# A change to a kernel

A Trainium2 kernel in raw Bass. Each change is traced through the code before it is run; then its result is given, and at the end why.

## The inputs

From the reference program:

~~~python
kernel_name = 'mk_seq_preln_d2_jaxref_r8_31c526'
~~~

The reference program's inputs, by name, type and shape:

~~~text
L0_attn_x: float32 [2, 1024, 128]
L0_attn_Wq: float32 [128, 128]
L0_attn_bq: float32 [128]
L0_attn_Wk: float32 [128, 128]
L0_attn_bk: float32 [128]
L0_attn_Wv: float32 [128, 128]
L0_attn_bv: float32 [128]
L0_attn_Wo: float32 [128, 128]
L0_attn_bo: float32 [128]
L0_ffn_w_gate: float32 [352, 128]
L0_ffn_w_up: float32 [352, 128]
L0_ffn_w_down: float32 [128, 352]
L1_attn_log_A: float32 [128, 32]
L1_attn_B_w: float32 [32, 128]
L1_attn_B_b: float32 [32]
L1_attn_C_w: float32 [32, 128]
L1_attn_C_b: float32 [32]
L1_attn_D_skip: float32 [128]
L1_attn_dt_w: float32 [128, 128]
L1_attn_dt_b: float32 [128]
L1_ffn_gate_w: float32 [128, 8]
L1_ffn_w1: float32 [8, 128, 512]
L1_ffn_b1: float32 [8, 512]
L1_ffn_w2: float32 [8, 512, 128]
L1_ffn_b2: float32 [8, 128]
~~~

## The kernel

This version passes the check below. Parts that the changes do not touch are left out, as marked.

~~~python
from contextlib import ExitStack
import numpy as np
import concourse.bass as bass
from concourse import mybir
F32 = mybir.dt.float32
BF16 = mybir.dt.bfloat16
F32R = mybir.dt.float32r
I32 = mybir.dt.int32
ALU = mybir.AluOpType
ACT = mybir.ActivationFunctionType
AX = mybir.AxisListType
P = 128
BATCH = 2
SEQ = 1024
TOKENS = BATCH * SEQ
D = 128
TILES = TOKENS // P
BANK = 512
CHUNKS = TOKENS // BANK
EPS = 1e-5
HEADS = 16
HD = D // HEADS
QUAD = 4
PASSES = BATCH * HEADS // QUAD
QC = QUAD * HD
KT = SEQ // P
PARTS = 3
PAIRED = ((0, 2), (0, 0), (0, 1), (1, 0), (1, 1), (2, 0))
COPIES = tuple(tuple(slice(r[0], r[-1] + 1, r[1] - r[0] if len(r) > 1 else 1) for r in
                     ([n for n, pair in enumerate(PAIRED) if pair[kind] == part] for part in range(PARTS))) for kind in range(2))
# ... lines 31 to 35 left out
STEPS = 2 * KT
MAX_TILES = 2
PASS_TILES = QUAD * KT
# ... lines 39 to 52 left out
EXPERTS = 8
HIDDEN = 512
HT = HIDDEN // P
UNITS = EXPERTS * CHUNKS
# ... lines 57 to 61 left out
def build_kernel(nc, i, out):
    ctx = ExitStack()
    def sb(name, shape, dt=F32):
        return ctx.enter_context(nc.sbuf_tensor(name, shape, dt))
    def sem(name):
        return ctx.enter_context(nc.semaphore(name))
    with ctx:
        ps = ctx.enter_context(nc.psum_tensor("ps", [P, 8, BANK], F32))
# ... lines 70 to 76 left out
        none_b = sb("none_b", [P, 2], BF16)
# ... lines 78 to 93 left out
        ssm_t = sb("ssm_t", [P, 3, D])
        b1t = sb("b1t", [P, EXPERTS * (HT + 1)])
        first = sb("first", [P, EXPERTS])
        phase = ExitStack()
        def sb(name, shape, dt=F32):
            return phase.enter_context(nc.sbuf_tensor(name, shape, dt))
        w4 = sb("w4", [P, 4, D])
# ... lines 101 to 107 stand in the diff
        qs, ks = ([pair[n] for pair in stacks] for n in range(2))
        qm, km = ([sb(f"{w}{n}", [P, 2, BANK], BF16) for n in range(SETS)] for w in ("qm", "km"))
        prob = sb("prob", [P, 8, BANK])
# ... lines 111 to 119 stand in the diff
        nmax_k = sb("nmax_k", [P, 2, 2, QUAD, 4])
        nmax_p = sb("nmax_p", [P, 32], BF16)
        nmax_t = sb("nmax_t", [P, 2, 32], BF16)
        o_sb = sb("o_sb", [P, 2, BANK])
        late = v[:].rearrange("p a k c -> p (a k c)")
        den = sb("den", [P, BATCH, HEADS * SEQ // P])
        rden = sq[:].rearrange("p (b t) c -> p b (t c)", b=BATCH)
# ... lines 127 to 148 left out
        dtb = sb("dtb", [P, 2, KT, D])
        dtxt = sb("dtxt", [P, BATCH, KT, D])
        bt = sb("bt", [P, BATCH, KT, NSTATE])
# ... lines 152 to 158 left out
        term = sb("term", [P, CHUNKS, BANK])
# ... lines 160 to 168 left out
        over("over_bt", BATCH * KT * NSTATE)
# ... lines 170 to 176 left out
        q_dram = nc.dram_tensor("q_dram", (PASSES, 2, len(PAIRED), QC, BANK), BF16, kind="Internal").ap()
        k_dram = nc.dram_tensor("k_dram", (PASSES, 2, len(PAIRED), QC, BANK), BF16, kind="Internal").ap()
        o_dram = nc.dram_tensor("o_dram", (PASSES, P, SEQ), F32, kind="Internal").ap()
        c_dram = nc.dram_tensor("c_dram", (EXPERTS, TOKENS), F32, kind="Internal").ap()
        s_dram = nc.dram_tensor("s_dram", (BATCH, NSTATE, SEQ), F32, kind="Internal").ap()
        r_dram = nc.dram_tensor("r_dram", (BATCH, HEADS, SEQ), F32, kind="Internal").ap()
        s_x = [sem(f"s_x{n}") for n in range(2)]
        s_w = sem("s_w")
        s_const = sem("s_const")
        s_centred = sem("s_centred")
        s_squared = sem("s_squared")
        s_var = sem("s_var")
        s_rstd = sem("s_rstd")
        s_normed = sem("s_normed")
        s_turned = sem("s_turned")
        s_xt = sem("s_xt")
        s_v1 = sem("s_v1")
        s_p1 = sem("s_p1")
# ... lines 195 to 201 stand in the diff
        s_part2 = sem("s_part2")
        s_part3 = sem("s_part3")
# ... lines 204 to 209 stand in the diff
        s_qk = [sem(f"s_qk{n}") for n in range(SETS)]
        s_qm = [sem(f"s_qm{n}") for n in range(SETS)]
        s_score = sem("s_score")
        s_max = sem("s_max")
        s_nmax = sem("s_nmax")
        s_nrow = [sem(f"s_nrow{n}") for n in range(2)]
        s_prow = [sem(f"s_prow{n}") for n in range(2)]
# ... lines 217 to 298 left out
        count = {"dve": 0, "pool": 0}
        def dve_step(ins):
            count["dve"] += 1
            ins.then_inc(s_v1, 1)
            nc.vector.wait_ge(s_v1, count["dve"])
        def pool_step(ins):
            count["pool"] += 1
            ins.then_inc(s_p1, 1)
            nc.gpsimd.wait_ge(s_p1, count["pool"])
        def bc(ap2, n):
            return ap2.unsqueeze(2).to_broadcast([ap2.shape[0], ap2.shape[1], n])
        PIECES = ((0, 0), (0, 1), (1, 1), (1, 0), (2, 0), (2, 1), (3, 0), (3, 1))
        def part(u, n):
            return parts[:, u, n] if u < 6 else num_b[:, (PARTS * (u - 6) + n) * BANK:(PARTS * (u - 6) + n + 1) * BANK]
# ... lines 313 to 316 left out
        def copies_of(u, part, group):
            c, kind = PIECES[u]
            dst = (q_dram, k_dram)[kind][4 * (c // 2) + group, c % 2, COPIES[kind][part]]
            src = part_rows(u, slice(QC * group, QC * (group + 1)))[:, part].unsqueeze(1)
            return dst.rearrange("n c t -> c n t"), src.to_broadcast([QC, dst.shape[0], BANK])
        def copy_to(u, copy, groups):
            c, kind = PIECES[u]
            dst = (q_dram, k_dram)[kind][4 * (c // 2) + groups.start:4 * (c // 2) + groups.stop, c % 2, copy]
            return dst, part_rows(u, slice(QC * groups.start, QC * groups.stop))[:, PAIRED[copy][kind]]
# ... lines 326 to 335 left out
        def unit_of(m):
            return FIRST_UNITS[m] if m < len(FIRST_UNITS) else divmod(m, CHUNKS)
# ... lines 338 to 348 left out
        def norm_dve_a(k, h, between=None):
            a, b = h * TILES // 2, (h + 1) * TILES // 2
            dve_step(nc.vector.tensor_reduce(stat[:, 0, a:b], x[:, a:b, :], AX.X, ALU.add))
# ... lines 352 to 355 left out
            nc.vector.scalar_tensor_tensor(xc[:, a:b, :], bc(stat[:, 0, a:b], D), -1.0 / D, x[:, a:b, :],
                                           ALU.mult, ALU.add).then_inc(s_centred, 1)
        def norm_dve_var(k, h):
            a, b = h * TILES // 2, (h + 1) * TILES // 2
            nc.vector.wait_ge(s_squared, 2 * k + h + 1 - 2 * (k >= 2))
            nc.vector.tensor_reduce(stat[:, 2, a:b], sq[:, a:b, :], AX.X, ALU.add).then_inc(s_var, 1)
        def norm_dve_scale(k, h):
# ... lines 363 to 366 left out
            nc.vector.tensor_tensor(xc[:, a:b, :], xc[:, a:b, :], bc(stat[:, 3, a:b], D),
                                    ALU.mult).then_inc(s_normed, 1)
        def norm_dve_mean(k, h):
            a, b = h * TILES // 2, (h + 1) * TILES // 2
            dve_step(nc.vector.tensor_reduce(stat[:, 0, a:b], x[:, a:b, :], AX.X, ALU.add))
            nc.vector.tensor_scalar(stat[:, 1, a:b], stat[:, 0, a:b], -1.0 / D, None, ALU.mult).then_inc(s_centred, 1)
# ... lines 373 to 381 left out
        def spread_act(k, h):
# ... lines 383 to 387 left out
            for t in range(a, b):
                ins = nc.scalar.activation(sq[:, t, :], x[:, t, :], ACT.Square, bias=stat[:, 1, t:t + 1],
                                           accum_out=stat[:, 2, t:t + 1])
            ins.then_inc(s_var, 1)
        def scale_act(k, h):
# ... lines 393 to 396 left out
            for t in range(a, b):
                ins = nc.scalar.activation(xc[:, t, :], x[:, t, :], ACT.Identity, scale=stat[:, 3, t:t + 1],
                                           bias=stat[:, 0, t:t + 1])
            ins.then_inc(s_normed, 1)
        def norm_pool(k, h):
# ... lines 402 to 406 left out
            pool_step(nc.gpsimd.tensor_scalar(stat[:, 3, a:b], stat[:, 2, a:b], 1.0 / D, EPS, ALU.mult, ALU.add))
            ins = nc.gpsimd.tensor_tensor(stat[:, 3, a:b], stat[:, 3, a:b], expo[:, a:b], ALU.pow)
            if (k, h) in ((1, 1), (2, 0)):
                pool_step(ins)
                ins = nc.gpsimd.tensor_tensor(stat[:, 0, a:b], stat[:, 1, a:b], stat[:, 3, a:b], ALU.mult)
            ins.then_inc(s_rstd, 1)
        def turn_pe(k, g, bank=None):
            bank = g if bank is None else bank
# ... lines 415 to 417 left out
            for j in range(4):
                mm = nc.tensor.transpose(ps[:, bank, j * P:(j + 1) * P], xc[:, 4 * g + j, :], ident[:])
            mm.then_inc(s_turned, 1)
        def turn_act(k, g, bank=None):
            bank = g if bank is None else bank
# ... lines 423 to 427 left out
            nc.scalar.activation(xt[:, g * BANK:(g + 1) * BANK], ps[:, bank, :], ACT.Copy).then_inc(s_xt, 1)
# ... lines 429 to 434 left out
        def quant(n, src, dst, ready, free=None, scaled=None, rounded=None, before_last=None):
# ... lines 436 to 442 left out
            dve_step(nc.vector.tensor_scalar(blk[:, 1], blk[:, 0], 1.0 / 6.0, 1e-12, ALU.mult, ALU.max))
            dve_step(nc.vector.reciprocal(blk[:, 2], blk[:, 1]))
            dve_step(nc.vector.scalar_tensor_tensor(blocks(q), blocks(src), -BELOW, bc(blk[:, 2], QB), ALU.mult, ALU.mult))
# ... lines 446 to 448 left out
                                             ALU.bitwise_and, ALU.bitwise_or))
            dve_step(nc.vector.scalar_tensor_tensor(q, e, HALF_STEP, q, ALU.add, ALU.add))
            if rounded:
                rounded()
            dve_step(nc.vector.scalar_tensor_tensor(q, e, HALF_STEP, q, ALU.add, ALU.subtract))
            if before_last:
                before_last()
# ... lines 456 to 463 stand in the diff
        HEAD_LOADS = 16 * 2 * 2
        STORES = 16 * PARTS
        @block.sync
        def _(sp):
            xv = i["L0_attn_x"].rearrange("b (t p) c -> p (b t) c", p=P)
            for h in range(2):
                sp.dma_start(x[:, 8 * h:8 * h + 8, :], xv[:, 8 * h:8 * h + 8, :]).then_inc(s_x[h], 16)
            sp.dma_start(ident[:], i["ident"]).then_inc(s_w, 16)
# ... lines 472 to 483 stand in the diff
                    src = i["L0_ffn_w_" + w]
                    sp.dma_start(wf[:, 3 * n * D:(3 * n + 2) * D].rearrange("p (t c) -> p t c", c=D),
                                 src[0:2 * P].rearrange("(t p) c -> p t c", p=P)).then_inc(s_wf, 16)
                    sp.dma_start(wf[0:FFN - 2 * P, (3 * n + 2) * D:(3 * n + 3) * D], src[2 * P:FFN]).then_inc(s_wf, 16)
                sp.dma_start(wf[:, 6 * D:WF], i["L0_ffn_w_down"]).then_inc(s_wf, 16)
            def load_scan_weights():
                col = lambda name: i["L1_attn_" + name].rearrange("(p o) -> p o", o=1)
# ... lines 491 to 493 left out
                for n in range(4):
                    rows = slice(NSTATE * n, NSTATE * (n + 1))
                    for m, w in enumerate("BC"):
# ... lines 497 to 505 left out
                for j in range(QUAD):
                    sp.dma_start(wo_late[32 * j:32 * j + HD], wt[STORED[1].stop + HD * j:STORED[1].stop + HD * (j + 1), 5, :]).then_inc(s_wo, 16)
            def store_part(u, part, group=0):
                sp.wait_ge((s_part1, s_part2, s_part3)[part], u + 1)
                sp.dma_start(*copies_of(u, part, group)).then_inc(s_parts_out[u], 16)
            def store_group(group):
                for u in range(CHUNKS):
                    for part in range(PARTS):
                        store_part(u, part, group)
            def group_stored(group):
                for u in range(CHUNKS):
                    sp.wait_ge(s_parts_out[u], STORES * (group + 1))
# ... lines 518 to 524 left out
            def load(it, p):
                for f in range(2):
                    load_stack(qs[p], q_dram, it, f, s_qk[p])
                    load_stack(ks[p], k_dram, it, f, s_qk[p])
# ... lines 529 to 536 left out
            for u, part in ((0, 0), (1, 0), (0, 1), (2, 0), (0, 2), (1, 1), (1, 2)):
                store_part(u, part)
# ... lines 539 to 543 left out
            load_stack(ks[0], k_dram, 0, 0, s_first)
            store_part(2, 2)
            for part in range(PARTS):
                store_part(3, part)
            sp.wait_ge(s_parts_out[2], STORES)
            load_stack(ks[0], k_dram, 0, 1, s_first)
            sp.wait_ge(s_parts_out[3], STORES)
            load_stack(qs[0], q_dram, 0, 1, s_second_half)
            store_group(1)
            store_maxima(0, 0, 0)
            group_stored(1)
            load_heads(1, 1, 0)
# ... lines 556 to 566 stand in the diff
                if more:
                    store_out(it, 0)
                if more:
                    store_maxima(it + 1, (p + 1) % SETS, 0)
                if meanwhile:
# ... lines 572 to 577 stand in the diff
            def load_out(b):
                sp.wait_ge(s_o_out[0], 16 * (4 * b + 4 - b + 1))
                sp.wait_ge(s_o_out[1], 16 * (4 * b + 4 - b + 1))
                rows = o_dram[4 * b:4 * b + 4 - b].rearrange("q (h r) t -> (q h) r t", r=32)
                sp.dma_start(den[STORED[b], b], rows[:, HD]).then_inc(s_od[b], 16)
                sp.dma_start(num[STORED[b], b * SEQ:(b + 1) * SEQ], rows[:, 0:HD]).then_inc(s_num, 16)
            def load_denominators(b):
# ... lines 585 to 587 left out
                sp.wait_ge(s_od[b], 32)
                sp.dma_start(rden[STORED[b], b], r_dram[b, 0:heads].unsqueeze(1).to_broadcast([heads, HD, SEQ])).then_inc(s_num, 16)
                sp.wait_ge(s_num, 32 * (b + 1))
                sp.sem_inc(s_ready, 1)
            def load_stored():
                load_out(1)
                load_denominators(1)
# ... lines 595 to 602 stand in the diff
            for it in range(PASSES):
                one_pass(it, it % SETS, it < PASSES - 1, it + SETS if it + SETS < PASSES else None,
                         {0: second_load, 1: second_batch, 2: load_ffn_weights, 3: load_scan_weights,
                          4: lambda: load_out(0), 5: lambda: load_denominators(0), 7: load_stored}.get(it))
            def load_expert(e, p):
                sp.dma_start(w12[p][:, 0], i["L1_ffn_w1"][bass.ds(e, 1)].rearrange("o c h -> c (o h)")).then_inc(s_w12[p], 16)
                sp.dma_start(w12[p][:, 1].rearrange("p (t c) -> p t c", c=D),
                             i["L1_ffn_w2"][bass.ds(e, 1)].rearrange("o (t p) c -> p (o t) c", p=P)).then_inc(s_w12[p], 16)
            def load_gate(e, p):
                sp.dma_start(gate[:, p], c_dram[bass.ds(e, 1)].to_broadcast([P, TOKENS])).then_inc(s_gate[p], 16)
# ... lines 613 to 618 left out
            def load_c(m):
                if m >= RING:
                    sp.wait_ge(s_hc, m - RING + 1)
                b, n = divmod(m, NSTATE)
                sp.dma_start(cbr[:, m % RING], s_dram[b, n:n + 1].to_broadcast([P, SEQ])).then_inc(s_c[m % RING], 16)
# ... lines 624 to 640 left out
            def load_half_gate(e, b):
                w = slice(b * SEQ, (b + 1) * SEQ)
                sp.dma_start(gate[:, e % 2, w], c_dram[e:e + 1, w].to_broadcast([P, SEQ])).then_inc(s_gate[e % 2], 16)
# ... lines 644 to 664 left out
            for c in range(CHUNKS):
                sp.wait_ge(s_final, c + 1)
                sp.dma_start(ov[:, 4 * c:4 * c + 4], x[:, 4 * c:4 * c + 4]).then_inc(s_out, 16)
            sp.wait_ge(s_out, 16 * CHUNKS)
        @block.gpsimd
        def _(pool):
            nc.gpsimd.memset(zero[:], 0.0)
            nc.gpsimd.memset(none_b[:], 0.0)
            nc.gpsimd.memset(wo_late[:], 0.0)
            nc.gpsimd.memset(ks[0][:], 1.0).then_inc(s_set[0], 1)
# ... lines 675 to 679 left out
            for n in range(SETS):
                ins = nc.gpsimd.memset(vq[n][:], 1.0)
            pool_step(ins)
            def third_part(u):
                b = u % 2
                pool.wait_ge(s_rest, u + 1)
                pool.wait_ge(s_part2, u + 1)
                nc.gpsimd.tensor_tensor(part(u, 2), rest[:, b], part(u, 1), ALU.subtract).then_inc(s_part3, 1)
            for u in range(2 * CHUNKS):
                b = u % 2
# ... lines 690 to 696 stand in the diff
                    third_part(u)
            def values(it, p):
                nc.gpsimd.tensor_copy(vq[p][:, :, :, 0:HD], v[:, bass.ds(it, 1)].rearrange(
                    "p o k (h d) -> p (o k) h d", d=HD)).then_inc(s_vq, 1)
            def store_maxima(it, p, half):
                pool.wait_ge(s_nmax, 2 * it + half + 1)
                for z in range(4):
                    pool.dma_start(maxima_rows(p, half, 1, z), nmax_t[32 * z + 16:32 * z + 32, half, :]).then_inc(s_prow[half], 16)
            def store_piece(u):
                pool.wait_ge(s_part1, u + 1)
# ... lines 707 to 710 left out
            pool.wait_ge(s_v, 4)
            for p in range(SETS):
                values(p, p)
            for n in range(1, SETS):
                nc.gpsimd.memset(ks[n][:], 1.0).then_inc(s_set[n], 1)
            store_maxima(0, 0, 0)
            for it in range(PASSES):
                if it < 2:
                    store_piece(CHUNKS + 2 * it)
                store_maxima(it, it % SETS, 1)
                if it < 2:
                    store_piece(CHUNKS + 2 * it + 1)
                if it + 1 < PASSES:
                    store_maxima(it + 1, (it + 1) % SETS, 0)
                if it + SETS < PASSES:
                    pool.wait_ge(s_pv, STEPS * (it + 1))
                    values(it + SETS, it % SETS)
# ... lines 728 to 731 left out
            def outflow(m):
# ... lines 733 to 736 left out
                nc.gpsimd.tensor_tensor(hc[:, m % RING], hst[:, m % RING], cbr[:, m % RING], ALU.mult).then_inc(s_hc, 1)
            def upper_weights(e):
# ... lines 739 to 742 left out
                nc.gpsimd.tensor_tensor(w12_h[e % 3][:], w12[p], zero[:].unsqueeze(2).to_broadcast([P, 2, HIDDEN]),
                                        ALU.subtract).then_inc(s_w_h, 1)
            def lower_weights(e):
                p = e % 2
                pool.wait_ge(s_w_h, e + 1)
                nc.gpsimd.tensor_tensor(w12_l[e % 3][:], w12[p], w12_h[e % 3][:].bitcast(F32), ALU.subtract).then_inc(s_w_l, 1)
# ... lines 749 to 769 left out
        def _(act):
            for h in range(2):
                norm_act(0, h)
            act.wait_ge(s_wt_ps, 1)
            nc.scalar.activation(wt[:, 0:4, :], ps[:, 4, :], ACT.Copy).then_inc(s_wt, 1)
            nc.scalar.activation(wt[:, 4:6, :], ps[:, 5, 0:2 * D], ACT.Copy).then_inc(s_wt, 1)
            nc.scalar.activation(bperm[:], ps[:, 5, 2 * D:2 * D + 4].rearrange("p (n k) -> p n k", k=2), ACT.Copy).then_inc(s_wt, 1)
# ... lines 777 to 788 stand in the diff
                    turn_act(0, 2)
                    turn_act(0, 3)
                if u % CHUNKS == CHUNKS - 1:
                    second_part(u)
            def one_pass(it, first, earlier, between={}):
                for s in range(STEPS):
                    if s in between:
# ... lines 796 to 805 left out
                    if s == KT:
# ... lines 807 to 809 left out
            def evacuate(it, half):
                act.wait_ge(s_pv, STEPS * it + KT * (half + 1))
                act.wait_ge(s_o_out[half], 16 * (it + 1))
                nc.scalar.activation(o_sb[:, half], ps[:, 7], ACT.Copy).then_inc(s_o, 1)
# ... lines 814 to 819 left out
            def turned_weights():
                act.wait_ge(s_wft_ps, 1)
                nc.scalar.activation(wgu_t[:], ps[:, 1:3, 0:FFN], ACT.Copy).then_inc(s_wft, 1)
                nc.scalar.activation(wd_t[:, 0:2], ps[:, 3, 0:2 * D].rearrange("p (t c) -> p t c", c=D), ACT.Copy).then_inc(s_wft, 1)
                nc.scalar.activation(wd_t[0:FFN - 2 * P, 2], ps[0:FFN - 2 * P, 3, 2 * D:3 * D], ACT.Copy).then_inc(s_wft, 1)
            def turned_x(g, bank):
                act.wait_ge(s_turned, 4 + g + 1)
                act.wait_ge(s_v_ps, 4)
                nc.scalar.activation(xt[:, g * BANK:(g + 1) * BANK], ps[:, bank, :], ACT.Copy).then_inc(s_xt, 1)
# ... lines 829 to 831 left out
            def turned_hidden(g):
                for j in range(3):
# ... lines 834 to 837 left out
                    nc.scalar.activation(hid_t[0:rows, j], ps[0:rows, 4 + j], ACT.Copy).then_inc(s_ht, 1)
            def evacuated(p):
                g, m = divmod(p, 2)
# ... lines 841 to 847 left out
                nc.scalar.activation(gu[:, g % 2, 1, w].rearrange("p (t c) -> p t c", c=FFN), ps[:, 2:4, 0:FFN],
                                     ACT.Copy).then_inc(s_silu, 1)
# ... lines 850 to 879 left out
            def first_parts(b):
                w = slice(b * SEQ, (b + 1) * SEQ)
                act.wait_ge(s_bc, BC_DONE[b])
                nc.scalar.activation(bcp[:, w], bc32[:, 0, w], ACT.Copy).then_inc(s_bp, 1)
# ... lines 884 to 888 left out
            def second_parts(b):
                w = slice(b * SEQ, (b + 1) * SEQ)
                act.wait_ge(s_rest3, b + 1)
                nc.scalar.activation(bcp[64:P, w], bc32[64:P, 0, w], ACT.Copy).then_inc(s_bp2, 1)
            def factors(m):
                b, n = divmod(m, NSTATE)
# ... lines 895 to 898 left out
            def turned_dtx(b, half):
                act.wait_ge(s_dxt_ps, 3 * b + half + 1)
                nc.scalar.activation(dtxt[:, b, 4 * half:4 * half + 4].rearrange("p k c -> p (k c)"), ps[:, 4 + half],
                                     ACT.Copy).then_inc(s_dxt, 1)
            def turned_b(b):
                act.wait_ge(s_dxt_ps, 3 * b + 3)
                nc.scalar.activation(bt[:, b].rearrange("p k n -> p (k n)"), ps[:, BT_BANK[b], 0:KT * NSTATE],
                                     ACT.Copy).then_inc(s_dxt, 1)
            def skipped(b):
                w = slice(b * SEQ, (b + 1) * SEQ)
                act.wait_ge(s_dt, 2 * b + 1)
                nc.scalar.activation(zt[:, w], xt[:, w], ACT.Copy, scale=cols[:, 3:4]).then_inc(s_skip, 1)
            def scaled(m):
                b, n = divmod(m, NSTATE)
# ... lines 913 to 916 left out
                for k in range(KT):
                    ins = nc.scalar.activation(dtb[:, t % 2, k], dtxt[:, b, k], ACT.Copy, scale=bt[:, b, k, n:n + 1])
                    if k % 4 == 3:
                        ins.then_inc(s_dtb, 1)
            act.wait_ge(s_dtw_ps, 1)
            nc.scalar.activation(ssm_t[:], ps[:, 0, 0:3 * D].rearrange("p (t c) -> p t c", c=D), ACT.Copy).then_inc(s_dtw, 1)
            nc.scalar.activation(b1t[:], ps[:, 0, 3 * D:3 * D + EXPERTS * (HT + 1)], ACT.Copy).then_inc(s_dtw, 1)
            nc.scalar.activation(sel_b[:], sel[:], ACT.Copy).then_inc(s_selb, 1)
# ... lines 925 to 958 left out
            def turn_and_round(g):
                turn_act(3, g, 4 + g % 2)
                nc.scalar.activation(xh[:, g * BANK:(g + 1) * BANK], ps[:, 4 + g % 2], ACT.Copy).then_inc(s_xh, 1)
# ... lines 962 to 964 left out
            def turned_gates(b):
                act.wait_ge(s_combt_ps, b + 1)
                nc.scalar.activation(comb_t[:, b * SEQ:(b + 1) * SEQ].rearrange("e (g t) -> e g t", t=BANK), ps[0:EXPERTS, 4:6],
                                     ACT.Copy).then_inc(s_combt, 1)
# ... lines 969 to 996 left out
            def unit(m, halfway=None):
                e, c = unit_of(m)
                act.wait_ge(s_l2, m + 1)
                for h in range(HT):
# ... lines 1001 to 1005 left out
                    if h % 2:
                        act.wait_ge(s_gelu, HT * (m + 1) + h + 1)
                        nc.scalar.activation(act_h[:, m % 2, h - 1:h + 1], act_t[:, m % 2, h - 1:h + 1],
                                             ACT.Copy).then_inc(s_act_h, 1)
# ... lines 1010 to 1018 left out
        def _(dve):
            nc.vector.memset(ps[:, 7], 0.0).then_inc(s_o, 1)
            nc.vector.memset(wf[:], 0.0).then_inc(s_wfz, 1)
            dve.wait_ge(s_x[0], 16)
            norm_dve_a(0, 0)
            dve.wait_ge(s_x[1], 16)
            norm_dve_a(0, 1, between=lambda: norm_dve_var(0, 0))
            norm_dve_scale(0, 0)
# ... lines 1027 to 1045 stand in the diff
                if u >= 2:
# ... lines 1047 to 1061 stand in the diff
                    for n in range(16):
                        u = 16 * half + n
                        qt, kk, pair = n // 4, n % 4 // 2, n % 2
                        dve.wait_ge(s_score, 32 * it + u + 1)
                        if whole:
                            nc.vector.tensor_reduce(nmax[:, half, n:n + 1], ps[:, 2 * pair:2 * pair + 2, :],
                                                    AX.XY, ALU.max, negate=True).then_inc(s_max, 1)
                        else:
# ... lines 1070 to 1083 left out
                    nc.vector.tensor_tensor(low, both, high, ALU.subtract).then_inc(s_mstep, 1)
# ... lines 1085 to 1094 left out
            def add_bias(b):
                for g in (2 * b, 2 * b + 1):
                    ins = nc.vector.tensor_tensor(x[:, 4 * g:4 * g + 4, :], x[:, 4 * g:4 * g + 4, :],
                                                  bo_all[:].unsqueeze(1).to_broadcast([P, 4, D]), ALU.add)
                dve_step(ins)
            def divide(b):
                w = slice(b * SEQ, (b + 1) * SEQ)
                dve.wait_ge(s_ready, b + 1)
                nc.vector.tensor_tensor(num[STORED[b], w], num[STORED[b], w], rden[STORED[b], b], ALU.mult).then_inc(s_att, 1)
            def divide_late(half):
# ... lines 1105 to 1115 left out
                dve_step(nc.vector.tensor_tensor(cells[:, :, 0:HD], cells[:, :, 0:HD], bc(cells[:, :, HD], HD), ALU.mult))
                nc.vector.transpose(late[:, half * BANK:(half + 1) * BANK], turned).then_inc(s_late, 1)
            def attention_out(b):
                for g in (2 * b, 2 * b + 1):
                    dve.wait_ge(s_y, g + 1)
                    nc.vector.tensor_tensor(x[:, 4 * g:4 * g + 4, :], x[:, 4 * g:4 * g + 4, :],
                                            ps[:, 4 * b + g % 2, :].rearrange("p (t c) -> p t c", c=D), ALU.add).then_inc(s_res, 1)
# ... lines 1123 to 1137 left out
            def hidden(g, halfway=None, multiplied=None, **order):
                for m in range(2):
# ... lines 1140 to 1144 left out
                    nc.vector.tensor_tensor(hid[:, g % 2, w], gu[:, g % 2, 0, w], gu[:, g % 2, 1, w],
                                            ALU.mult).then_inc(s_hid, 1)
# ... lines 1147 to 1149 left out
            def down(g):
                dve.wait_ge(s_down, g + 1)
                nc.vector.tensor_tensor(x[:, 4 * g:4 * g + 4, :], x[:, 4 * g:4 * g + 4, :],
                                        ps[:, 7].rearrange("p (t c) -> p t c", c=D), ALU.add).then_inc(s_res, 1)
# ... lines 1154 to 1164 left out
            def bc_projected(c):
                w = slice(c * BANK, (c + 1) * BANK)
                for n in range(1 + c // 2):
                    dve.wait_ge(s_zps, 3 * c + n + 2)
                    nc.vector.tensor_scalar(bc32[:, n, w], ps[:, (B_BANK, C_BANK)[n][c]], cols[:, 1 + n:2 + n], None, ALU.add).then_inc(s_bc, 1)
            def softplus_u(b):
# ... lines 1171 to 1174 left out
                nc.vector.tensor_scalar(grown(b), dt[:, w], 1.0, None, ALU.add).then_inc(s_u, 1)
            def b_rest(b):
                w = slice(b * SEQ, (b + 1) * SEQ)
                dve.wait_ge(s_bp, b + 1)
                nc.vector.tensor_tensor(bc32[64:P, 0, w], bc32[64:P, 0, w], bcp[64:P, w], ALU.subtract).then_inc(s_rest3, 1)
            def softplus_lost(b):
                w = slice(b * SEQ, (b + 1) * SEQ)
                dve.wait_ge(s_u, b + 1)
                nc.vector.scalar_tensor_tensor(dt[:, w], grown(b), 1.0, dt[:, w], ALU.subtract, ALU.subtract).then_inc(s_lost, 1)
                dve.wait_ge(s_lost, b + 1)
            def softplus_dt(b):
                w = slice(b * SEQ, (b + 1) * SEQ)
                dve.wait_ge(s_ln, b + 1)
                dve_step(nc.vector.tensor_tensor(logs(b), logs(b), dt[:, w], ALU.subtract))
                nc.vector.scalar_tensor_tensor(dt[:, w], zt[:, w], 0.0, logs(b), ALU.max, ALU.add).then_inc(s_dt, 1)
            def inflow_factor(b):
                w = slice(b * SEQ, (b + 1) * SEQ)
                dve.wait_ge(s_dt, 2 * b + 1)
                nc.vector.tensor_tensor(dtx[:, w], dt[:, w], xt[:, w], ALU.mult).then_inc(s_dt, 1)
            def b_lost(b):
                w = slice(b * SEQ, (b + 1) * SEQ)
                dve.wait_ge(s_bp2, b + 1)
                nc.vector.tensor_tensor(bcp[96:P, w], bc32[96:P, 0, w], bcp[96:P, w], ALU.subtract).then_inc(s_bp3, 1)
            def inflow(m):
# ... lines 1199 to 1202 left out
                nc.vector.tensor_tensor(inflow_ps(m), dtx[:, b * SEQ:(b + 1) * SEQ].rearrange("p (k t) -> p k t", k=2),
                                        inflow_ps(m), ALU.mult).then_inc(s_dbx, 1)
            def scan(m):
# ... lines 1206 to 1212 left out
                nc.vector.tensor_tensor_scan(hst[:, m % RING], abar[:, m % RING], inflow_ps(m).rearrange("p k t -> p (k t)"),
                                             0.0, ALU.mult, ALU.add).then_inc(s_scan, 1)
            def add_scanned(b):
                dve.wait_ge(s_y3, NSTATE * (b + 1))
                nc.vector.tensor_tensor(x_half(x, b), x_half(x, b), ps[:, 6:8].rearrange("p k t -> p (k t)"),
                                        ALU.add).then_inc(s_res, 1)
# ... lines 1219 to 1225 left out
            nc.vector.tensor_scalar(a_neg[:], a_neg[:], -1.0, None, ALU.mult).then_inc(s_a, 1)
# ... lines 1227 to 1250 left out
            def lower_x(c):
                w = slice(c * BANK, (c + 1) * BANK)
                dve.wait_ge(s_xh, c + 1)
                nc.vector.tensor_tensor(xl[:, w], ps[:, 4 + c % 2], xh[:, w].bitcast(F32), ALU.subtract).then_inc(s_xl, 1)
            def pick_two(b):
                t = slice(8 * b, 8 * b + 8)
                row = lambda n: bc(top[:, n, t], EXPERTS)
                order = first[:].unsqueeze(1).to_broadcast([P, 8, EXPERTS])
# ... lines 1259 to 1261 left out
                for n in range(2):
                    dve_step(nc.vector.tensor_reduce(top[:, n, t], left, AX.X, ALU.max))
                    dve_step(nc.vector.tensor_tensor(key[:, n, t], left, row(n), ALU.is_equal))
                    dve_step(nc.vector.tensor_tensor(key[:, n, t], key[:, n, t], order, ALU.mult))
                    dve_step(nc.vector.tensor_reduce(top[:, 6 + n, t], key[:, n, t], AX.X, ALU.max))
                    dve_step(nc.vector.tensor_tensor(is01[:, n, t], key[:, n, t], row(6 + n), ALU.is_equal))
                    if n == 0:
                        dve_step(nc.vector.scalar_tensor_tensor(comb[:, t], is01[:, 0, t], FAR_BELOW, lg[:, t], ALU.mult, ALU.add))
                        left = comb[:, t]
                nc.vector.tensor_tensor(top[:, 2, t], top[:, 1, t], top[:, 0, t], ALU.subtract).then_inc(s_diff, 1)
            def gates(b):
                t = slice(8 * b, 8 * b + 8)
                dve.wait_ge(s_ediff, b + 1)
                dve_step(nc.vector.tensor_scalar(top[:, 4, t], top[:, 3, t], 1.0, None, ALU.add))
                dve_step(nc.vector.reciprocal(top[:, 4, t], top[:, 4, t]))
                dve_step(nc.vector.tensor_tensor(top[:, 5, t], top[:, 3, t], top[:, 4, t], ALU.mult))
                for n in range(2):
                    ins = nc.vector.tensor_tensor(is01[:, n, t], is01[:, n, t], bc(top[:, 4 + n, t], EXPERTS), ALU.mult)
                dve_step(ins)
                nc.vector.tensor_tensor(comb[:, t], is01[:, 0, t], is01[:, 1, t], ALU.add).then_inc(s_comb, 1)
            for m in range(5, BATCH * NSTATE):
# ... lines 1283 to 1294 left out
                if m == 20:
                    dve_step(nc.vector.tensor_reduce(first[:], tri[:], AX.X, ALU.add))
                    dve_step(nc.vector.tensor_scalar(first[:], first[:], -1.0, float(EXPERTS), ALU.mult, ALU.add))
# ... lines 1298 to 1313 left out
            def second_parts(m):
                for h in (0, 2):
                    dve.wait_ge(s_act_h, 2 * m + h // 2 + 1)
                    nc.vector.tensor_tensor(act_l[:, m % 2, h:h + 2], act_t[:, m % 2, h:h + 2],
                                            act_h[:, m % 2, h:h + 2].bitcast(F32), ALU.subtract).then_inc(s_act_l, 1)
            def combine(m):
# ... lines 1320 to 1325 left out
                if e == EXPERTS - 1:
                    nc.vector.scalar_tensor_tensor(term[:, c], ps[:, 6 + m % 2], shift, gate[:, e % 2, w], ALU.add, ALU.mult).then_inc(s_moe, 1)
                    return
                if e == 0:
                    nc.vector.scalar_tensor_tensor(acc[:, w], ps[:, 6 + m % 2], shift, gate[:, 0, w], ALU.add, ALU.mult).then_inc(s_moe, 1)
                    return
                nc.vector.scalar_tensor_tensor(term[:, 0], ps[:, 6 + m % 2], shift, gate[:, e % 2, w], ALU.add, ALU.mult).then_inc(s_term, 1)
                dve.wait_ge(s_term, sum(unit_of(j)[0] > 0 for j in range(m + 1)))
                nc.vector.tensor_tensor(acc[:, w], acc[:, w], term[:, 0], ALU.add).then_inc(s_moe, 1)
            def add_experts(c):
                dve.wait_ge(s_back, c + 1)
                nc.vector.tensor_tensor(x[:, 4 * c:4 * c + 4, :], x[:, 4 * c:4 * c + 4, :],
                                        ps[:, BACK_BANK[c]].rearrange("p (t c) -> p t c", c=D), ALU.add).then_inc(s_final, 1)
# ... lines 1339 to 1343 left out
            nc.vector.tensor_tensor(hc[:, last % RING], hst[:, last % RING], cbr[:, last % RING], ALU.mult).then_inc(s_hc, 1)
# ... lines 1345 to 1363 left out
            for m in range(6, UNITS):
                second_parts(m)
                combine(m - 1)
            for c in range(2):
                add_experts(c)
            combine(UNITS - 1)
            for c in range(2, CHUNKS):
# ... lines 1371 to 1379 stand in the diff
            for n, (w, order) in enumerate(((0, 0), (0, 1), (1, 0), (1, 1), (2, 2), (3, 2))):
                nc.tensor.matmul(ps[:, 4 + n // 4, (n % 4) * D:(n % 4 + 1) * D], w4[:, w, :],
# ... lines 1382 to 1398 stand in the diff
                mm.then_inc(s_proj, 1)
            def project_values(g):
                pe.wait_ge(s_xt, g + 1)
                for j in range(4):
                    t = 4 * g + j
                    mm = nc.tensor.matmul(ps[:, g, j * P:(j + 1) * P], xt[:, t * P:(t + 1) * P], wt[:, 4, :],
                                          start=True, stop=True)
                mm.then_inc(s_v_ps, 1)
# ... lines 1407 to 1412 stand in the diff
            project_values(1)
            for u in range(CHUNKS, 2 * CHUNKS):
                project_in(u)
            project_values(2)
            project_values(3)
            def score_half(it, p, t, kk):
                half, h, q = t // 16, t % 16 // 4, t % 4
                if kk == 0 and not (isinstance(it, int) and it == 0 and t < 2):
                    pe.wait_ge(s_max, 32 * it + t - 1)
                mm = nc.tensor.matmul(ps[:, 2 * (t % 2) + kk], qs[p][side(h, PROD), half, h // 2, q * P:(q + 1) * P],
                                      ks[p][side(h, PROD), kk, h // 2, :], start=True, stop=True)
# ... lines 1424 to 1433 left out
            def tiles_ahead(it, p, s, more):
                for n in range(MAX_TILES):
                    t = LEAD + MAX_TILES * s + n
                    if t < PASS_TILES:
                        yield it, p, t
                    elif more:
                        yield it + 1, (p + 1) % SETS, t - PASS_TILES
            def one_pass(it, p, first, more, loads=None, between={}):
                for s in range(STEPS):
                    if s in between:
                        between[s]()
                    half, kt = divmod(s, KT)
# ... lines 1446 to 1448 left out
                    if more and LEAD + MAX_TILES * s == PASS_TILES:
# ... lines 1450 to 1453 left out
                    for j in range(QUAD):
# ... lines 1455 to 1457 left out
                        nc.tensor.matmul(ps[:, 4 + (first + n) % 3], ks[p][side(j), kt // 4, j // 2, kt % 4 * P:(kt % 4 + 1) * P],
# ... lines 1459 to 1474 left out
            def products(it, p, s):
                half, kt = divmod(s, KT)
# ... lines 1477 to 1481 left out
                for j in range(QUAD):
                    mm = nc.tensor.matmul(ps[32 * j:32 * j + VW, 7], vq[p][:, kt, j, :], prob[:, (4 * s + j) % 8],
                                          start=(kt == 0), stop=(kt == KT - 1))
                mm.then_inc(s_pv, 1)
            pe.wait_ge(s_first, 16 * 2 * 3)
            pe.wait_ge(s_v, 4)
            for t in range(LEAD):
                if t == PASS_TILES // 2:
# ... lines 1490 to 1495 stand in the diff
                pe.wait_ge(s_att, b + 1)
                if b:
                    pe.wait_ge(s_exp, 4 * STEPS * PASSES)
                    pe.wait_ge(s_wo, 16 * QUAD)
                for g in (2 * b, 2 * b + 1):
                    if b:
                        pe.wait_ge(s_late, g % 2 + 1)
                    for j in range(4):
                        t = 4 * g + j
                        mm = nc.tensor.matmul(ps[:, 4 * b + g % 2, j * P:(j + 1) * P], num[STORED[b], t * P:(t + 1) * P],
                                              wt[STORED[b], 5, :], start=True, stop=not b)
# ... lines 1507 to 1522 left out
            def turn_x(g, bank):
                for j in range(4):
                    mm = nc.tensor.transpose(ps[:, bank, j * P:(j + 1) * P], sq[:, 4 * g + j, :], ident[:])
# ... lines 1526 to 1588 left out
            def project(c):
                pe.wait_ge(s_xt, 8 + c // 2 * 2 + 2)
                for n, bank in enumerate((Z_BANK[c], B_BANK[c], C_BANK[c])):
# ... lines 1592 to 1600 left out
                    nc.tensor.matmul(ps[:, bank], ssm_t[:, n], xt[:, c * BANK:(c + 1) * BANK],
# ... lines 1602 to 1614 left out
            def fill(m):
                b, n = divmod(m, NSTATE)
                if m >= 2:
                    pe.wait_ge(s_scan, m - 1)
                if turned(m):
                    t = turned_before(m)
                    for k in range(KT):
# ... lines 1622 to 1625 left out
                else:
                    pick = sel_b[:, n:n + 1].to_broadcast([P, P])
# ... lines 1628 to 1638 left out
            def turn_b(b):
                if b:
                    pe.wait_ge(s_dxt, 3 * b + 1)
                for k in range(KT):
# ... lines 1643 to 1645 left out
            def clear_total(b):
                if b:
                    pe.wait_ge(s_res, 8 + b)
                for k in range(2):
                    nc.tensor.matmul(ps[:, 6 + k], none_b[:, 0:1].to_broadcast([P, P]), bcp[:, b * SEQ + k * BANK:b * SEQ + (k + 1) * BANK],
                                     start=True, stop=False)
            def total(m):
                b, n = divmod(m, NSTATE)
                pe.wait_ge(s_hc, m + 1)
                if n == 0:
                    clear_total(b)
                    pe.wait_ge(s_skip, b + 1)
                    for k in range(KT):
                        nc.tensor.matmul(ps[:, 6 + k // 4, k % 4 * P:(k % 4 + 1) * P], zt[:, b * SEQ + k * P:b * SEQ + (k + 1) * P], ident[:],
                                         start=False, stop=False, is_transpose=True)
                for k in range(KT):
# ... lines 1662 to 1689 left out
            for m in range(LAG, BATCH * NSTATE):
# ... lines 1691 to 1693 left out
                if m == LAG:
                    pe.wait_ge(s_z, CHUNKS)
# ... lines 1696 to 1735 left out
            def turn_acc(c):
                pe.wait_ge(s_moe, 2 + UNITS - 2 * CHUNKS + c + 1)
                if c >= 2:
                    pe.wait_ge(s_gelu, HT * UNITS + c - 1)
                nc.tensor.matmul(ps[:, BACK_BANK[c]], none_b[:, 0:1].to_broadcast([P, P]), bcp[:, 0:BANK], start=True, stop=False)
# ... lines 1741 to 1743 left out
            def turn_term(c):
                pe.wait_ge(s_moe, 2 + UNITS - CHUNKS + c + 1)
# ... lines 1746 to 1778 left out
def constants():
# ... lines 1780 to 1785 left out
    perm = np.zeros((2, P, P), f32)
    perm[0, order, np.arange(P)] = 1
    perm[1, order ^ 1, np.arange(P)] = 1
    sel = np.zeros((P, NSTATE), f32)
    for part in (0, 64, 96):
        sel[part + np.arange(NSTATE), np.arange(NSTATE)] = 1
    tri = np.tril(np.ones((EXPERTS, EXPERTS), f32), -1)
    return {
        "ident": np.eye(P, dtype=f32),
        "perm": perm,
# ... lines 1796 to 1798 left out
        "sin": np.tile(np.sin(ang) * sign, (HEADS, 1)).astype(f32)[order],
    }
def kernel(**inputs):
# ... lines 1802 to 1805 left out
    for name, a in {**inputs, **constants()}.items():
        a = np.ascontiguousarray(a)
        arrays["in_" + name] = a
        aps[name] = nc.dram_tensor("in_" + name, a.shape, mybir.dt.from_np(a.dtype), kind="ExternalInput").ap()
    out = nc.dram_tensor("out_x", (BATCH, SEQ, D), F32, kind="ExternalOutput").ap()
# ... lines 1811 to 1813 left out
~~~

## The check

Each version is built for the chip and then run in the instruction-level simulator with its race detector on. The run must end, and the outputs must be finite and agree with the reference within bounds. A version can fail by a data race, a semaphore race, a deadlock, NaN or inf, wrong values, a read of memory that it has not written, or a refusal by the build. The simulator fills memory that was never written with NaN and refuses most reads of bytes that still belong to an earlier tile.

## Change 1, to the kernel above

~~~diff
--- before.py
+++ after.py
@@ -101,7 +101,7 @@
         perm = sb("perm", [P, 2, P])
         cos = sb("cos", [P, SEQ])
         sin = sb("sin", [P, SEQ])
-        rot = sb("rot", [P, 2, 3, BANK])
+        rot = sb("rot", [P, 2, 2, BANK])
         rest = sb("rest", [P, 2, BANK])
         parts = sb("parts", [P, 6, PARTS, BANK], BF16)
         stacks = [[sb(f"{w}{n}", [P, 2, QUAD // 2, BANK], BF16) for w in ("qs", "ks")] for n in reversed(range(SETS))][::-1]
@@ -111,9 +111,8 @@
         vq = [sb(f"vq{n}", [P, KT, QUAD, VW]) for n in range(SETS)]
         v = sb("v", [P, PASSES, KT, QC])
         wt = sb("wt", [P, 6, D])
-        bqk = sb("bqk", [P, 2])
+        bqkv = sb("bqkv", [P, 3])
         bperm = sb("bperm", [P, 2, 2])
-        bv_all = sb("bv_all", [P, D])
         bo_all = sb("bo_all", [P, D])
         wo_late = sb("wo_late", [P, D])
         nmax = sb("nmax", [P, 2, 16])
@@ -195,7 +194,7 @@
         s_wt_ps = sem("s_wt_ps")
         s_wt = sem("s_wt")
         s_proj = sem("s_proj")
-        s_rope_read = sem("s_rope_read")
+        s_turned_rope = sem("s_turned_rope")
         s_rope = sem("s_rope")
         s_part1 = sem("s_part1")
         s_rest = sem("s_rest")
@@ -204,6 +203,8 @@
         s_parts_out = [sem(f"s_parts_out{n}") for n in range(2 * CHUNKS)]
         s_v_ps = sem("s_v_ps")
         s_v = sem("s_v")
+        s_bvo = sem("s_bvo")
+        s_bo = sem("s_bo")
         s_set = [sem(f"s_set{n}") for n in range(SETS)]
         s_first = sem("s_first")
         s_second_half = sem("s_second_half")
@@ -456,8 +457,8 @@
             if free:
                 nc.vector.wait_ge(*free)
             nc.vector.tensor_tensor(blocks(dst), blocks(q), bc(blk[:, 1], QB), ALU.mult).then_inc(s_quant, 1)
-        N_W = 8
-        N_CONST = 4
+        N_W = 9
+        N_CONST = 3
         N_W34 = 3 + 16 + 6
         STORED = (slice(0, P), slice(0, 3 * P // 4))
         LOADS = 16 * 2 * 2 * 2
@@ -472,12 +473,11 @@
             for n, w in enumerate(("Wq", "Wk", "Wv", "Wo")):
                 sp.dma_start(w4[:, n, :], i["L0_attn_" + w]).then_inc(s_w, 16)
             sp.dma_start(perm[:], i["perm"].rearrange("n p c -> p n c")).then_inc(s_w, 16)
-            for n, b in enumerate(("bq", "bk")):
-                sp.dma_start(bqk[:, n:n + 1], i["L0_attn_" + b].rearrange("(p o) -> p o", o=1)).then_inc(s_w, 16)
+            for n, b in enumerate(("bq", "bk", "bv")):
+                sp.dma_start(bqkv[:, n:n + 1], i["L0_attn_" + b].rearrange("(p o) -> p o", o=1)).then_inc(s_w, 16)
             sp.dma_start(cos[:], i["cos"]).then_inc(s_const, 16)
             sp.dma_start(sin[:], i["sin"]).then_inc(s_const, 16)
-            for b, t in (("bv", bv_all), ("bo", bo_all)):
-                sp.dma_start(t[:], i["L0_attn_" + b].rearrange("(o c) -> o c", o=1).to_broadcast([P, D])).then_inc(s_const, 16)
+            sp.dma_start(bo_all[:], i["L0_attn_bo"].rearrange("(o c) -> o c", o=1).to_broadcast([P, D])).then_inc(s_const, 16)
             def load_ffn_weights():
                 sp.wait_ge(s_wfz, 1)
                 for n, w in enumerate(("gate", "up")):
@@ -556,11 +556,12 @@
             load_heads(1, 1, 1)
             sp.wait_ge(s_set[1], 1)
             load(1, 1)
+            store_group(2)
             def one_pass(it, p, more, again=None, meanwhile=None):
                 store_maxima(it, p, 1)
                 if it == 0:
-                    store_group(2)
                     group_stored(2)
+                    store_group(3)
                 if it + 2 < PASSES:
                     for f in range(2):
                         load_heads(it + 2, (p + 2) % SETS, f)
@@ -572,6 +573,8 @@
                     meanwhile()
                 if more:
                     store_out(it, 1)
+                if it == 0:
+                    group_stored(3)
                 if again is not None:
                     sp.wait_ge(s_pv, STEPS * (it + 1))
                     load(again, p)
@@ -595,8 +598,6 @@
             def second_load():
                 sp.wait_ge(s_set[2], 1)
                 load(2, 2)
-                store_group(3)
-                group_stored(3)
             def second_batch():
                 for u in range(CHUNKS, 2 * CHUNKS):
                     sp.wait_ge(s_parts_out[u], 2 * STORES)
@@ -690,7 +691,7 @@
                 pool.wait_ge(s_part1, u + 1)
                 if u >= 2:
                     pool.wait_ge(s_part3, u - 1)
-                nc.gpsimd.tensor_tensor(rest[:, b], rot[:, b, 2], part(u, 0), ALU.subtract).then_inc(s_rest, 1)
+                nc.gpsimd.tensor_tensor(rest[:, b], rot[:, b, 1], part(u, 0), ALU.subtract).then_inc(s_rest, 1)
                 if u % CHUNKS:
                     third_part(u - 1)
                 if u % CHUNKS == CHUNKS - 1:
@@ -777,12 +778,20 @@
             def second_part(u):
                 act.wait_ge(s_rest, u + 1)
                 nc.scalar.activation(part(u, 1), rest[:, u % 2], ACT.Copy).then_inc(s_part2, 1)
+            def values(g):
+                b, k0 = divmod(4 * g, KT)
+                act.wait_ge(s_v_ps, g + 1)
+                nc.scalar.activation(v[:, 4 * b:4 * b + 4, k0:k0 + 4, :].rearrange("p q j c -> p j q c"),
+                                     ps[:, g, :].rearrange("p (j q c) -> p j q c", j=4, c=QC), ACT.Copy).then_inc(s_v, 1)
             turn_act(0, 0)
             turn_act(0, 1)
             for u in range(2 * CHUNKS):
                 b = u % 2
+                if u in (CHUNKS, 2 * CHUNKS - 1):
+                    values(0 if u == CHUNKS else 2)
+                    values(1 if u == CHUNKS else 3)
                 act.wait_ge(s_rope, u + 1)
-                nc.scalar.activation(part(u, 0), rot[:, b, 2], ACT.Copy).then_inc(s_part1, 1)
+                nc.scalar.activation(part(u, 0), rot[:, b, 1], ACT.Copy).then_inc(s_part1, 1)
                 if u % CHUNKS:
                     second_part(u - 1)
                 if u == 2:
@@ -1027,19 +1036,10 @@
             norm_dve_var(0, 1)
             dve.wait_ge(s_const, 16 * N_CONST)
             dve.wait_ge(s_wt, 3)
-            def values(g):
-                b, k0 = divmod(4 * g, KT)
-                dve.wait_ge(s_v_ps, g + 1)
-                for j in range(4):
-                    ins = nc.vector.tensor_tensor(v[:, 4 * b:4 * b + 4, k0 + j, :],
-                                                  ps[:, g, j * P:(j + 1) * P].rearrange("p (q c) -> p q c", c=QC),
-                                                  bv_all[:].rearrange("p (q c) -> p q c", c=QC), ALU.add)
-                ins.then_inc(s_v, 1)
+            dve.wait_ge(s_bvo, 1)
+            nc.vector.tensor_tensor(bo_all[:], bo_all[:], ps[:, 3, 0:D], ALU.add).then_inc(s_bo, 1)
             for u in range(2 * CHUNKS):
                 c, kind = PIECES[u]
-                if u == CHUNKS:
-                    values(0)
-                    values(1)
                 b = u % 2
                 t0 = (c % 2) * BANK
                 dve.wait_ge(s_proj, u + 1)
@@ -1047,15 +1047,12 @@
                     dve.wait_ge(s_rest, u - 1)
                 nc.vector.scalar_tensor_tensor(rot[:, b, 0], ps[:, 4 + 2 * b], bperm[:, 0, kind:kind + 1],
                                                cos[:, t0:t0 + BANK], ALU.add, ALU.mult)
-                ins = nc.vector.scalar_tensor_tensor(rot[:, b, 1], ps[:, 5 + 2 * b], bperm[:, 1, kind:kind + 1],
-                                                     sin[:, t0:t0 + BANK], ALU.add, ALU.mult)
-                ins.then_inc(s_rope_read, 1)
-                dve.wait_ge(s_rope_read, u + 1)
-                nc.vector.tensor_tensor(rot[:, b, 2], rot[:, b, 0], rot[:, b, 1], ALU.add).then_inc(s_rope, 1)
+                nc.vector.scalar_tensor_tensor(ps[:, 5 + 2 * b], ps[:, 5 + 2 * b], bperm[:, 1, kind:kind + 1],
+                                               sin[:, t0:t0 + BANK], ALU.add, ALU.mult).then_inc(s_turned_rope, 1)
+                dve.wait_ge(s_turned_rope, u + 1)
+                nc.vector.tensor_tensor(rot[:, b, 1], rot[:, b, 0], ps[:, 5 + 2 * b], ALU.add).then_inc(s_rope, 1)
                 if u == 0:
                     norm_dve_scale(0, 1)
-            values(2)
-            values(3)
             def maxima(it):
                 whole = isinstance(it, int) and it == 0
                 for half in range(2):
@@ -1371,9 +1368,9 @@
                 add_experts(c)
         @block.tensor
         def _(pe):
-            def keep_running(count):
+            def keep_running(count, bank=3):
                 for n in range(count):
-                    nc.tensor.matmul(ps[:, 3], none_b[:, 0:1].to_broadcast([P, P]), ks[0][:, 0, 0], start=True, stop=True)
+                    nc.tensor.matmul(ps[:, bank], none_b[:, 0:1].to_broadcast([P, P]), ks[0][:, 0, 0], start=True, stop=True)
             pe.wait_ge(s_set[0], 1)
             keep_running(14)
             pe.wait_ge(s_w, 16 * N_W)
@@ -1382,17 +1379,18 @@
                                  ident[:] if order == 2 else perm[:, order],
                                  start=True, stop=True, is_transpose=True)
             for n in range(2):
-                mm = nc.tensor.matmul(ps[:, 5, 2 * D + 2 * n:2 * D + 2 * n + 2], perm[:, n], bqk[:], start=True, stop=True)
+                mm = nc.tensor.matmul(ps[:, 5, 2 * D + 2 * n:2 * D + 2 * n + 2], perm[:, n], bqkv[:, 0:2], start=True, stop=True)
             mm.then_inc(s_wt_ps, 1)
             keep_running(10)
             turn_pe(0, 0)
             turn_pe(0, 1)
             pe.wait_ge(s_wt, 3)
+            nc.tensor.matmul(ps[:, 3, 0:D], bqkv[:, 2:3].to_broadcast([P, P]), wt[:, 5, :], start=True, stop=True).then_inc(s_bvo, 1)
             def project_in(u):
                 c, kind = PIECES[u]
                 pe.wait_ge(s_xt, c + 1)
                 if u >= 2:
-                    pe.wait_ge(s_rope_read, u - 1)
+                    pe.wait_ge(s_rope, u - 1)
                 for n in range(2):
                     mm = nc.tensor.matmul(ps[:, 4 + 2 * (u % 2) + n], wt[:, 2 * kind + n, :],
                                           xt[:, c * BANK:(c + 1) * BANK], start=True, stop=True)
@@ -1407,6 +1405,7 @@
             for u in range(CHUNKS - 1):
                 project_in(u)
             turn_pe(0, 2)
+            pe.wait_ge(s_bo, 1)
             turn_pe(0, 3)
             project_in(CHUNKS - 1)
             project_values(0)
@@ -1490,6 +1489,8 @@
                     pe.wait_ge(s_second_half, 32)
                 score_half(0, 0, t, 0)
                 score_half(0, 0, t, 1)
+                if t >= PASS_TILES // 2:
+                    keep_running(1, 4)
             for it in range(PASSES - 1):
                 one_pass(it, it % SETS, 4 * STEPS * it, True, it // SETS + 1)
             def project_out(b):
~~~

### Trace

1. The hunks in order.
 - `rot` shrinks from 3 to 2 slots (4096 bytes per partition less), `bqk` becomes `bqkv` (12 bytes instead of 8), and `bv_all` goes (512 bytes less).
 - `s_rope_read` becomes `s_turned_rope`; `s_bvo` and `s_bo` are new.
 - `N_W` is 9 and `N_CONST` is 3; the bias loads move.
 - `store_group(2)`, `store_group(3)` and `group_stored(3)` move on the sync queue.
 - Pool and ACT read `rot[:, b, 1]`.
 - `values(g)` moves from DVE to ACT, without the bias. DVE adds bank 3 to `bo_all`.
 - The rope product now lands in bank `5 + 2 * b`.
 - PE gets a bias matmul into bank 3, a wait on `s_bo`, `project_in` waiting on `s_rope`, and `keep_running(1, 4)`.

2. Load counts. `s_w` gets ident 1, weights 4, perm 1 and biases 3, making 9 = `N_W`. `s_const` gets cos, sin and bo, making 3 = `N_CONST`. Both totals agree, so the waits cover every byte of `bqkv` and `bo_all`.

3. Does the algebra hold? Softmax weights sum to one after division, so dropping bv from `v` removes exactly bv from the attention output. The matmul gives out[m, n] = sum over k of bv[k] * wt[k, 5, n]. `wt[:, 5]` is `w4[:, 3]` turned with `ident` (order 2), so its rows are in natural order, as in `project_out`. The `o_dram` rows are ordered pass, head, r, which is also natural. Each partition of bank 3 therefore holds bv times Wo, and `add_bias` adds the sum in `bo_all` to x. The values agree.

4. Bank 3. `keep_running` writes it on PE, then the bias matmul follows `pe.wait_ge(s_wt, 3)`, which also covers the ACT copy into `wt[:, 4:6]`. DVE waits on `s_bvo` 1 before reading. The next PE write to bank 3 is `turn_pe(0, 3)`, behind `pe.wait_ge(s_bo, 1)`. `turn_pe(0, 2)` uses bank 2, and `project_in` uses 4 to 7. No write meets the read.

5. Can this form a cycle? DVE reaches the `s_bvo` wait after `norm_dve_scale(0, 0)`, which frees groups 0 and 1. PE needs those for `turn_pe(0, 0)` and `(0, 1)`, then `s_wt` 3. The printed ACT lines put the `s_wt` copies after `norm_act` of both halves and `s_wt_ps`. None needs `norm_dve_scale(0, 1)`, which comes after rope 0. PE needs that scaling only at `turn_pe(0, 2)`, and `project_in(2)` needs `s_rope` 1. All advance.

6. The rope at u = 0, 2 and 7.
 - u = 0: the first op writes `rot[:, 0, 0]` from bank 4. The second reads and writes bank 5 in place, F32, which suits the Trainium skill's PSUM rule on 4-byte writes. DVE waits `s_turned_rope` 1, then adds, with only one PSUM input.
 - u = 2: `project_in(2)` waits `s_rope` 1, so banks 4 and 5 have been read by rope 0's final add. The old wait after the second op would have been too early; the new one covers it. Writing `rot[:, 0, 1]` waits `s_rest` 1; that Pool op itself waited `s_part1` 1, so both readers of the slot are done.
 - u = 7: banks 6 and 7 wait `s_rope` 6, which covers u = 5. Slot 1 waits `s_rest` 6.
 `rot[:, b, 0]` is rewritten two pieces later, after DVE has waited on `s_turned_rope` of the piece between, which came behind the old add on a strict FIFO engine.

7. ACT `values`. For g = 1, `divmod(4, 8)` is (0, 4); for g = 2 it is (1, 0). The output is [128, 4, 4, 32] with strides 32, 256, 1; the PSUM view is j, q, c with strides 128, 32, 1. That is the old mapping, three free dims. At u = 4 ACT waits `s_v_ps` 2; PE needs `project_in(3)`, that is `s_rope` 2, already met. At u = 7 it waits `s_v_ps` 3 and 4; PE needs `project_in(7)`, that is `s_rope` 6, and ACT already passed `s_rope` 7. No cycle.

8. `s_v` 4 used to imply that all ropes had ended; now it may arrive before rope 7. Who relied on it? PE scores for t = 0 and 1 write banks 0 to 3, whose last readers are exactly the ACT `values`. Pool reads only `v`. The later products in bank 7 follow exponentials of scores, and score t waits `s_max`, which DVE raises after all ropes.

9. `keep_running(1, 4)` writes bank 4 from t = 16. Can rope 6 still read bank 4? `score_half(0, 0, 16, 0)` has waited `s_max` >= 15, and DVE raises that only in `maxima(0)`, behind rope 7. Closed. Its moving operand `ks[0][:, 0, 0]` was filled by the memset of 1.0 and by loads covered by `s_first` 96. A reload into `ks[0]` waits `s_pv` 16. `maxima_rows` is left out; the constant 1.0 set into `ks` points to the maxima living in `qs`. The zero weights leave zeros in bank 4, and the pass's first score there overwrites it on the same engine.

10. DMA order. `store_group(2)` follows `group_stored(1)`. `group_stored(2)` waits 144 on `s_parts_out[0..3]` with only three groups issued; `store_group(3)` comes after it, and `group_stored(3)` waits 192. No increment of a later group can fill an earlier wait. Readers: `load_heads(2, ...)` and `second_load` come after `group_stored(2)`. The pass-3 `load(again, p)` comes after `group_stored(3)`, as does `load_heads(3, ...)` in pass 1. The parts sources are ready since units 0 to 3 were all stored before.

11. Space falls, but the phase tensors after `rot` shift down by 4096 bytes, and those after `bv_all` further. Late tensors overlay that phase; most of the lines that fix their positions (127 to 176) and the `over` helper are left out, so this cannot be settled here. `bo_all` in `add_bias` is read by DVE long after later DVE waits passed its write.

12. Forecast: every new wait found its producer. The riskiest new access is `keep_running(1, 4)` on bank 4, closed by `pe.wait_ge(s_max, 32 * it + t - 1)`. The shifted overlay is the one remaining doubt. A pass is expected.

Verdict before the run: it passes the check (chance of passing: 82 in 100).

### Result

The version passed the check. It also gave the right result on a Trainium2 chip.

## Why change 1 passed

A near version failed with a semaphore race:

~~~text
SemaphoreRace: SP (I-204) waits for semaphore $122 s_parts_out0 >= 144, which can be met by SP (I-150) (incremented it to 112), SP (I-152) (incremented it to 128), SP (I-154) (incremented it to 144) and also by SP (I-179) (incremented it to 160), SP (I-181) (incremented it to 176), SP (I-183) (incremented it to 192): on hardware the wait may pass after either.
~~~

From that version to this one:

~~~diff
--- before.py
+++ after.py
@@ -561,6 +561,6 @@
                 store_maxima(it, p, 1)
                 if it == 0:
+                    group_stored(2)
                     store_group(3)
-                    group_stored(2)
                 if it + 2 < PASSES:
                     for f in range(2):
~~~

The change moves `store_group(3)` up to directly after `group_stored(2)`, a wait on the same semaphores `s_parts_out[0..3]`. That is where it could most easily break.

Each store adds 16, and `STORES` is 16 * 3 = 48 per group. `group_stored(2)` therefore waits for 48 * 3 = 144. In this version it stands before `store_group(3)`, so only three groups have been issued and 144 can come only from their stores.

The near version swapped the two lines. Its message shows this on `s_parts_out0`: the wait for 144 can be met by increments to 112, 128 and 144 (group 2), and also by those to 160, 176 and 192 (group 3). `load_heads(2, ...)` and `second_load` rely on that wait, so they could have read `q_dram` or `k_dram` before group 2 landed. That consequence is not run.

The deciding rule is in the message and in the Trainium skill's DMA page: DMAs in flight together that share a semaphore can fill each other's count, and completion is not in issue order.

`group_stored(3)` waits for 192, the total of all four groups, and stands before `load(again, p)`.

The printed lines also close the compute side: `s_rope` guards the bank now rewritten in place, and `s_bo` guards bank 3.

The trace in hindsight. Step 10 decided it: it set 144 against three issued groups and 192 against four, and stated that no later group can fill an earlier wait. In the near version a later group can fill the earlier wait, which is the fault in its message.

Step 11's doubt about shifted overlays rested on left-out lines; the simulator pass and the correct result on the chip settle it for this version. Step 9's remark that the maxima live in `qs` was a guess from the memset of `ks`, and the closure of bank 4 does not need it. Step 12 named `keep_running(1, 4)` as the riskiest access, while the only failure shown lies in the lines of step 10.

To carry over. When DMA stores counted on a shared semaphore are moved earlier, check for each wait on it that no later group has been issued before that wait, unless that group's increments are ordered after the increments that the wait counts, or the awaited value is the total of everything issued.
